# A change to a kernel

A Trainium2 kernel in raw Bass. Each change is traced through the code before it is run; then its result is given, and at the end why.

## The inputs

From the reference program:

~~~python
kernel_name = 'mk_gps_d1_gnn_r8_9b73bc'
~~~

The reference program's inputs, by name, type and shape:

~~~text
x: float32 [1250, 512]
src: int32 [21250]
dst: int32 [21250]
L0_gnn_gate_W: float32 [512, 4]
L0_gnn_gate_b: float32 [4]
L0_gnn_Wl: float32 [4, 2, 512, 512]
L0_gnn_bl: float32 [4, 2, 512]
L0_gnn_Wr: float32 [4, 2, 512, 512]
L0_mix_w_qkv: float32 [512, 1536]
L0_mix_w_out: float32 [512, 512]
L0_mix_b_out: float32 [512]
L0_ffn_gate_w: float32 [16, 512]
L0_ffn_expert_bias: float32 [16]
L0_ffn_shared_gate_up: float32 [1024, 512]
L0_ffn_shared_down: float32 [512, 512]
L0_ffn_expert_gate_up: float32 [16, 1024, 512]
L0_ffn_expert_down: float32 [16, 512, 512]
~~~

## The kernel

This version passes the check below. Parts that the changes do not touch are left out, as marked.

~~~python
import math
from contextlib import ExitStack
import concourse.bass as bass
from concourse import mybir
from concourse.alu_op_type import AluOpType as ALU
F32, F32R, BF16 = mybir.dt.float32, mybir.dt.float32r, mybir.dt.bfloat16
I16, I32, U32 = mybir.dt.int16, mybir.dt.int32, mybir.dt.uint32
ACT = mybir.ActivationFunctionType
AX = mybir.AxisListType
P = 128
N, D, E = 1250, 512, 21250
NT = math.ceil(N / P)
NP = NT * P
LAST = N - (NT - 1) * P
KD = D // P
# ... lines 16 to 31 left out
GE = 4
GSEL = 2
GTILES = (GSEL * N + GE * P) // P
# ... lines 35 to 37 left out
K2 = 2 * KD
# ... lines 39 to 54 left out
def program(nc, x, src, dst, gate_w, gate_b, wl, bl, wr, w_qkv, w_out, b_out, ffn_gate, ffn_bias,
# ... lines 56 to 60 left out
    size = {F32: 4, F32R: 4, BF16: 2, I16: 2, I32: 4, U32: 4}
    place = [0]
    def here(name, shape, dtype):
        n = size[dtype]
        for s in shape[1:]:
            n *= s
        t = at(name, shape, dtype, place[0])
        place[0] += (n + 31) // 32 * 32
        assert base + place[0] <= nc.sbuf_usable_end, (name, place[0])
        return t
# ... lines 71 to 112 left out
    idx8 = here("idx8", [P, NT, 8], U32)
# ... lines 114 to 143 left out
    agt = [here(f"agt{s}", [P, KD, P], F32R) for s in "HL"]
    owt = [here(f"owt{s}", [P, KD, P], F32R) for s in "HL"]
    assert place[0] <= R0
    GL = at("GL", [P, NT, D], F32R, X0 + NT * D * 4)
    XN_H = at("XN_H", [P, NT, D], F32R, R0)
    place[0] = R0
    GH = here("GH", [P, NT, D], F32R)
    AXT = here("AXT", [P, KD, NP], F32)
    W1R = at("W1R", [P, K2, D], F32, place[0] + K2 * D * 4)
    W1 = [here(f"W1{s}", [P, K2, D], F32R) for s in "HL"]
    W20 = place[0]
    W2R = at("W2R", [P, K2, D], F32, place[0] + K2 * D * 4)
    W2 = [here(f"W2{s}", [P, K2, D], F32R) for s in "HL"]
    tr = [here(f"tr{i}", [P, D], F32) for i in range(2)]
# ... lines 158 to 170 stand in the diff
    upper4 = here("upper4", [P, P], F32)
    ones4 = here("ones4", [P, P], F32)
    cnt4 = here("cnt4", [P, 6, GE], F32)
    cnt4_i = here("cnt4_i", [P, GE], I32)
    rank4 = here("rank4", [P, NT, GE], F32)
    tmp4 = here("tmp4", [P, NT, GE], F32)
    astage = [here(f"astage{i}", [P, AROW], F32) for i in range(2)]
    assert place[0] <= W20 + 2 * K2 * D * 4
    place[0] = X0 + NT * D * 4
    GUW = [here(f"GUW{s}", [P, 2, KD, GU], F32R) for s in "HL"]
    DNW = [here(f"DNW{s}", [P, 2, KD, D], F32R) for s in "HL"]
    raw = here("raw", [P, WB, D], F32)
    xg = here("xg", [P, ROW], F32)
# ... lines 184 to 189 left out
    meta = here("meta", [P, 2, 2], F32)
    y_gate = here("y_gate", [P, 1], F32)
    y_tok = here("y_tok", [P, 1], U32)
# ... lines 193 to 205 left out
    f8i = here("f8i", [P, NT, 8], U32)
# ... lines 207 to 210 left out
    pref = here("pref", [P, NT, NE], F32)
    tmp16 = here("tmp16", [P, NT, NE], F32)
    gsel = here("gsel", [P, TOPK, NT], F32)
    gsum = here("gsum", [P, 2, NT], F32)
    sl = here("sl", [P, TOPK, NT], F32)
    sl_u = here("sl_u", [P, TOPK, NT], U32)
    cnt = here("cnt", [P, 6, NE], F32)
    cnt_i = here("cnt_i", [P, NE], I32)
    live = here("live", [P, 4, NE], F32)
    io16p = here("io16p", [P, NE], F32)
    which = here("which", [P, 2, NE, NE], F32)
    upper = here("upper", [P, P], F32)
    ones2 = here("ones2", [P, P], F32)
# ... lines 224 to 230 stand in the diff
    ready = {n: sem(n) for n in (
        "x_zero", "edge_fill", "edge_in", "wqkv_in", "small_in", "consts", "chain", "pool_chain",
        "edge_keys", "edge_pe", "edge_bounds", "bounds_out", "xn_done", "var_done", "std_done",
        "xt_pe", "xt_done", "lg_pe", "ex_max", "ex_exp",
        "q_pe", "q_exp", "q_done", "k_pe", "k_exp", "k_done", "v_pe", "v_done", "kv_pe", "kv_done",
        "at_pe", "den_pe", "den_done", "at_factor", "at_whole", "at_h", "at_done", "wo_h", "wo_l", "o_pe", "o_done", "mix_setup",
        "hot_ready", "lhot_ready", "long_pe", "long_done", "at_ready", "win_pe", "win_done",
        "bias_added", "xn_h", "xn_l", "conv_done", "conv_l", "ag_low_pe", "ag_pe", "ag_inv", "ag_scaled", "ag_tpe", "ag_done",
        "gm_made", "gm_sel", "gm_rank", "gm_slots", "gs_fill", "gs_put", "gs_in",
        "ar_pe", "ar_h", "ar_d", "ar_made", "x_out", "w1_in", "w2_in", "w1_h", "w1_l", "w2_h", "w2_l", "b1_in", "b2_in",
        "hs_h", "hs_l", "l1_pe", "t_done", "gh_done", "gl_done",
        "ar_in", "ow_in", "cv_pe", "cv_h", "cv_d", "cv_l", "ag2_pe", "ag2_s", "agt_pe", "agt_h", "agt_l",
        "owt_pe", "owt_h", "owt_l", "pr_pe", "ep_read", "ep_done", "meta_ok", "g_chain", "g_idx", "y2_added",
# ... lines 244 to 252 left out
    S = ready
# ... lines 254 to 256 left out
    def wait_first(eng, name, value):
        eng.wait_ge(S[name], value)
        eng.sem_inc(S["waited"], 1)
    def tiles_of(eng, e):
        s = eng.value_load(gn_i[0:1, e:e + 1], min_val=e, max_val=GTILES - GE + e)
        n = eng.value_load(gn_i[0:1, GE + e:GE + e + 1], min_val=1, max_val=NT)
        return s, n
    def tiles_made(eng):
        s, n = tiles_of(eng, GE - 1)
        return eng.snap(s + n, min_val=GE, max_val=GTILES)
    def tile_counter(eng, name):
        count = eng.alloc_register(name)
        eng.reg_mov(count, 0)
        return count
    def tiles_before(eng, count, e):
        return eng.snap(count, min_val=e, max_val=GTILES - GE + e)
    def chosen_tiles(eng, count, e, n, tile, between=lambda: None):
        tile(tiles_before(eng, count, e), True)
        eng.reg_add(count, count, 1)
        between()
        with eng.If(n > 1):
            with eng.Fori(1, n):
                tile(eng.snap(count, min_val=e + 1, max_val=GTILES - GE + e), False)
                eng.reg_add(count, count, 1)
    def counts_banks():
        return [(B[5][:, :], 0, 4), (B[6][:, :], 4, 4), (B[7][:, 0:2 * P], 8, 2)]
    def routed_tile(eng, count):
        eng.reg_add(count, count, 1)
        return eng.snap(count, min_val=1, max_val=ROUTED + 1)
    def bank4(b):
        return B[b][:, :].rearrange("p (k n) -> p k n", k=KD)
# ... lines 288 to 307 left out
    def _(sp):
# ... lines 309 to 326 left out
        for t in range(NT, TILES + 1, per):
            n = min(per, TILES + 1 - t)
            sp.dma_start(slots[t * P:(t + n) * P, :].rearrange("(t p) c -> p t c", p=P),
                         fill[:, :].unsqueeze(1).to_broadcast([P, n, ROW])).then_inc(S["f_filled"], 16)
# ... lines 331 to 334 left out
            for k, t in ((0, wr), (KD, wl)):
                sp.dma_start(W1R[:, k:k + KD, :], t[e, 0].rearrange("(k p) n -> p k n", p=P)).then_inc(S["w1_in"], 16)
        def second_weights(e):
            for k, t in ((0, wr), (KD, wl)):
                sp.dma_start(W2R[:, k:k + KD, :], t[e, 1].rearrange("(k p) n -> p k n", p=P)).then_inc(S["w2_in"], 16)
        def row_bias(dest, e, m, name):
            sp.dma_start(dest[:, :], bl[e, m, :].partition_broadcast(P)).then_inc(S[name], 16)
        sp.wait_ge(S["o_pe"], NT)
        first_weights(0)
        sp.wait_ge(S["o_done"], NT)
        sp.dma_start(out[0:(NT - 1) * P, :].rearrange("(t p) d -> p t d", p=P), X[:, 0:NT - 1, :]).then_inc(S["x_out"], 16)
        sp.dma_start(out[(NT - 1) * P:N, :], X[0:LAST, NT - 1, :]).then_inc(S["x_out"], 16)
# ... lines 347 to 353 stand in the diff
            sp.dma_start(counts[i * P:(i + 1) * P, :], astage[i % 2][:, :]).then_inc(t_out[i % 2], 16)
        sp.wait_ge(S["gs_put"], 16 * NT * GSEL)
        sp.dma_start(gs[:, :, :], chosen_ids.rearrange("(t p) c -> p t c", p=P)).then_inc(S["gs_in"], 16)
# ... lines 357 to 362 stand in the diff
                        for t in t_out:
# ... lines 364 to 370 stand in the diff
                        wait_first(sp, "ep_read", s + 1)
                        row_bias(b2, e, 1, "b2_in")
            sp.wait_ge(S["l1_pe"], (e + 1) * NT)
            if e + 1 < GE:
                first_weights(e + 1)
                row_bias(b1, e + 1, 0, "b1_in")
        for r in range(WB // RB):
            w = sh_gu[r * RB * P:(r + 1) * RB * P, :] if r < 2 else sh_dn
            sp.dma_start(raw[:, r * RB:(r + 1) * RB, :], w.rearrange("(q p) d -> p q d", p=P)).then_inc(raw_in[r], 16)
        made = tiles_made(sp)
        wait_first(sp, "pr_pe", made)
        sp.dma_start(fg_raw[:, :], ffn_gate).then_inc(S["f_small"], 16)
# ... lines 383 to 388 stand in the diff
                         out[t0 * P:(t0 + X_TILES) * P, :].rearrange("(t p) d -> p t d", p=P)).then_inc(x_in[t0 // X_TILES], 16)
        sp.wait_ge(S["x_zero"], 2)
        sp.dma_start(X[0:LAST, NT - 1, :], out[(NT - 1) * P:N, :]).then_inc(x_in[-1], 16)
        def expert_at(j):
            return sp.value_load(nt_i[0:1, bass.ds(LIVE_OF + j, 1)], min_val=0, max_val=NE - 1)
        def raw_blocks(e, r):
            w = ex_gu[bass.ds(e, 1), r * RB * P:(r + 1) * RB * P, :] if r < 2 else ex_dn[bass.ds(e, 1)]
            sp.dma_start(raw[:, r * RB:(r + 1) * RB, :], w.rearrange("o (q p) d -> p (o q) d", p=P)).then_inc(raw_in[r], 16)
        tile_no = sp.alloc_register("sp_tile")
        sp.reg_mov(tile_no, NT - 1)
        def next_rows():
            g = sp.snap(tile_no, min_val=NT - 1, max_val=TILES - 1)
# ... lines 401 to 431 left out
    def _(pool):
        done = [0]
        def link(ins):
            done[0] += 1
            ins.then_inc(S["pool_chain"], 1)
            pool.wait_ge(S["pool_chain"], done[0])
# ... lines 438 to 444 left out
        link(pool.affine_select(out=ident[:, :], in_=ident[:, :], compare_op=ALU.not_equal, fill=1.0,
                                base=0, pattern=[[-1, P]], channel_multiplier=1))
        link(pool.memset(valid[:, :], 1.0))
        link(pool.affine_select(out=valid[:, :], in_=valid[:, :], compare_op=ALU.is_ge, fill=0.0,
                                base=N - 1, pattern=[[-P, NT]], channel_multiplier=-1))
# ... lines 450 to 471 left out
        link(pool.affine_select(out=heads[:, :, :], in_=heads[:, :, :], compare_op=ALU.is_ge, fill=0.0,
                                base=0, pattern=[[P, HP], [1, P]], channel_multiplier=-P // 2))
        link(pool.affine_select(out=heads[:, :, :], in_=heads[:, :, :], compare_op=ALU.is_ge, fill=0.0,
                                base=P // 2 - 1, pattern=[[-P, HP], [-1, P]], channel_multiplier=P // 2))
        pool.wait_ge(S["bounds_out"], 1)
        for h in range(HP):
            last = pool.tensor_copy(V[:, :, h, P:P + 1], valid[:, :].unsqueeze(2))
# ... lines 479 to 482 left out
        pool.tensor_tensor(X[:, :, :], X[:, :, :], bo[:, :].unsqueeze(1).to_broadcast([P, NT, D]), ALU.add)\
            .then_inc(S["bias_added"], 1)
        for i in range(NT):
            pool.wait_ge(S["xn_h"], i + 1)
            pool.tensor_tensor(XN_L[:, i, :], XN[:, i, :], XN_H[:, i, :].bitcast(F32), ALU.subtract).then_inc(S["xn_l"], 1)
# ... lines 488 to 490 left out
        pool.iota(padid[:, :], pattern=[[0, 16]], base=N, channel_multiplier=1)
        pool.memset(ones4[:, :], 1.0)
        pool.memset(yg[:, :], 0.0)
        link(pool.memset(upper4[:, :], 1.0))
        link(pool.affine_select(out=upper4[:, :], in_=upper4[:, :], compare_op=ALU.is_gt, fill=0.0,
                                base=0, pattern=[[1, P]], channel_multiplier=-1))
# ... lines 497 to 499 left out
        for i in range(NT):
            r = P if i < NT - 1 else LAST
            for k in range(GSEL):
                pool.indirect_dma_start(
                    out=chosen_ids, out_offset=bass.IndirectOffsetOnAxis(ap=sl4_u[0:r, k, i:i + 1], axis=0),
                    in_=nid[0:r, i, :], in_offset=None).then_inc(S["gs_put"], 16)
        pool.wait_ge(S["f_filled"], 16 * (1 + math.ceil((TILES + 1 - NT) / 8)))
        pool.indirect_dma_start(
            out=out, out_offset=bass.IndirectOffsetOnAxis(ap=padid[:, 0:1], axis=0),
            in_=yg[:, :], in_offset=None, compute_op=ALU.add).then_inc(S["y2_added"], 16)
        def take(which, g):
            pool.tensor_copy(idx[which][:, :], gs[:, bass.ds(g, 1), 0]).then_inc(S["g_idx"], 1)
        def row_counts():
            pool.indirect_dma_start(
                out=arow[:, :], out_offset=None, in_=counts,
                in_offset=bass.IndirectOffsetOnAxis(ap=idx[0][:, 0:1], axis=0)).then_inc(S["ar_in"], 16)
# ... lines 516 to 519 left out
        take(0, 0)
        pool.wait_ge(S["g_idx"], 1)
        row_counts()
        def add_chosen(g, taken):
            wait_first(pool, "ep_done", g + 1)
            take(2, g)
            wait_first(pool, "g_idx", taken)
            pool.indirect_dma_start(
                out=out, out_offset=bass.IndirectOffsetOnAxis(ap=idx[2][:, 0:1], axis=0),
                in_=yg[:, :], in_offset=None, compute_op=ALU.add).then_inc(S["y2_added"], 16)
        def own_rows(g, taken, stored=None):
            wait_first(pool, "owt_pe", g + 1)
            take(1, g)
            if stored is not None:
                for t in t_out:
                    pool.wait_ge(t, stored)
            wait_first(pool, "g_idx", taken)
            pool.indirect_dma_start(
# ... lines 538 to 564 stand in the diff
        for t in x_in:
            pool.wait_ge(t, 32)
        link(pool.memset(XR[:, :, D:ROW], 0.0))
        pool.memset(XR[:, :, GCOL + TOPK:GCOL + TOPK + 1], 1.0)
        pool.iota(XR[:, :, SCOL + TOPK], pattern=[[P, NT]], base=0, channel_multiplier=1, **imprecise)
        link(pool.iota(XR[:, :, TCOL], pattern=[[P, NT]], base=0, channel_multiplier=1, **imprecise))
        pool.sem_inc(S["f_consts"], 1)
        pool.iota(io16[:, :], pattern=[[1, NE]], base=0, channel_multiplier=0, **imprecise)
        pool.iota(io16p[:, :], pattern=[[1, NE]], base=1, channel_multiplier=0, **imprecise)
        pool.iota(slot[:, :], pattern=[[0, 1]], base=0, channel_multiplier=1, **imprecise)
        pool.memset(ones2[:, :], 1.0)
        link(pool.memset(upper[:, :], 1.0))
        link(pool.affine_select(out=upper[:, :], in_=upper[:, :], compare_op=ALU.is_gt, fill=0.0,
# ... lines 578 to 580 left out
        pool.iota(meta[:, :, 1], pattern=[[0, 2]], base=DUMP, channel_multiplier=1, **imprecise)
        pool.memset(nt_i[:, 0:1], NT)
        link(pool.memset(meta[:, :, 0], 0.0))
# ... lines 584 to 622 left out
    def _(act):
# ... lines 624 to 689 left out
        def counts_high(g):
            act.wait_ge(S["cv_pe"], g + 1)
            for bank, a, n in counts_banks()[0:2]:
                last = act.activation(conv[:, a:a + n, :], bank.rearrange("p (a n) -> p a n", n=P), ACT.Copy)
            last.then_inc(S["cv_h"], 1)
# ... lines 695 to 712 left out
            act.wait_ge(S["ag_pe"], i + 1)
            act.wait_ge(S["ag_inv"], i + 1)
            if i >= 2:
                act.wait_ge(S["ag_tpe"], i - 1)
            act.activation(tr[i % 2][:, :], B[3 + i % 2][:, :], ACT.Copy, scale=inv_nat[:, i:i + 1]).then_inc(S["ag_scaled"], 1)
            if i + 2 < NT:
                act.activation(aconv[i % 2][:, :, :], AT[:, :, cols(i + 2)], ACT.Copy).then_inc(S["conv_done"], 1)
        act.sem_inc(S["ag2_s"], 1)
        act.wait_ge(S["gm_slots"], 1)
        def own_high(g):
            act.wait_ge(S["owt_pe"], g + 2)
            act.activation(owt[0][:, :, :], bank4(4), ACT.Relu).then_inc(S["owt_h"], 1)
        def chosen_tile(g, first):
# ... lines 726 to 741 stand in the diff
                u = e * NT + i
                if u + 2 < GE * NT:
# ... lines 744 to 749 stand in the diff
                    counts_high(0)
            _, n = tiles_of(act, e)
            def next_weights():
# ... lines 753 to 758 stand in the diff
            act.activation(dest, bank4(PREP_BANKS[q % PRING]), ACT.Copy).then_inc(S["prep_h"], 1)
        act.wait_ge(S["var_done"], 2)
        act.activation(rstd[:, 1, :], rstd[:, 0, :], ACT.Sqrt).then_inc(S["std_done"], 1)
        act.preload_act_table(ACT.Sigmoid)
        def logits_out(i):
            act.wait_ge(S["f_lg"], i + 1)
            act.activation(lgT[:, cols(i)], B[5][0:NE, 0:P], ACT.Copy).then_inc(S["f_lgdone"], 1)
        for i in range(NT):
            act.wait_ge(S["xt_pe"], NT + i + 1)
            act.activation(xft[i % 2][:, :, :], bank4(i % 2), ACT.Copy).then_inc(S["xt_done"], 1)
            if i >= 1:
                logits_out(i - 1)
        logits_out(NT - 1)
        act.wait_ge(S["xt_tpe"], 1)
        act.activation(xt[0][:, :, :], bank4(2), ACT.Copy).then_inc(S["xt_h"], 1)
# ... lines 774 to 776 left out
        def xt_high(n):
            act.wait_ge(S["xt_tpe"], n)
            act.activation(xt[0][:, :, :], bank4(2), ACT.Copy).then_inc(S["xt_h"], 1)
# ... lines 780 to 787 left out
        def tile(e, first, shared_next=None):
            g = act.snap(tile_no, min_val=0, max_val=TILES - 1)
            par = (e + 1) & 1 if first else None
            def blocks(*qs):
                for q in qs if first else ():
# ... lines 793 to 797 left out
                    act.activation(dest.rearrange("p o k n -> p (o k) n"), bank4(PREP_BANKS[q % PRING]),
# ... lines 799 to 807 left out
            act.activation(ht[0][:, :, :], bank4(2), ACT.Copy).then_inc(S["ht_h"], 1)
# ... lines 809 to 813 left out
    def _(dve):
        done = [0]
        def link(ins):
            done[0] += 1
            ins.then_inc(S["chain"], 1)
            dve.wait_ge(S["chain"], done[0])
        def normalise(dest, round):
# ... lines 821 to 832 left out
            link(dve.tensor_tensor(rstd[:, 3, :], rstd[:, 2, :], rstd[:, 2, :], ALU.mult))
            link(dve.tensor_tensor(rstd[:, 3, :], rstd[:, 3, :], rstd[:, 0, :], ALU.mult))
            link(dve.tensor_scalar(rstd[:, 3, :], rstd[:, 3, :], -0.5, 1.5, ALU.mult, ALU.add))
            link(dve.tensor_tensor(rstd[:, 3, :], rstd[:, 3, :], rstd[:, 2, :], ALU.mult))
            for i in range(NT):
                dve.tensor_scalar(dest[:, i, 0:D], X[:, i, :], mv[:, i, 0:1], rstd[:, 3, i:i + 1],
                                  ALU.subtract, ALU.mult).then_inc(S["xn_done"], 1)
# ... lines 840 to 846 left out
        link(dve.scalar_tensor_tensor(e_f[:, :, 3, :], e_f[:, :, 2, :], float(KEY), e_f[:, :, 0, :],
                                      op0=ALU.mult, op1=ALU.add))
# ... lines 849 to 860 left out
        link(dve.scalar_tensor_tensor(ok[:, 2, :], ok[:, 0, :], win[:, 1:2], ok[:, 2, :], op0=ALU.is_lt, op1=ALU.mult))
        link(dve.tensor_tensor(ok[:, 0, :], ok[:, 2, :], it_t[:, 0, :], ALU.mult))
        link(dve.tensor_tensor(ok[:, 1, :], ok[:, 2, :], it_t[:, 1, :], ALU.mult))
        link(dve.tensor_reduce(lohi[:, 0:2], ok[:, 0:2, :], AX.X, ALU.max))
        link(dve.tensor_scalar(lohi[:, 2:3], lohi[:, 1:2], -1.0, 256.0, ALU.mult, ALU.add))
# ... lines 866 to 871 left out
        link(dve.tensor_tensor(row_d[:, :], row_f[:, 2 * NW:3 * NW], row_f[:, NW:2 * NW], ALU.subtract))
# ... lines 873 to 878 left out
        link(dve.tensor_tensor(lg[:, :, 0:GE], B[6][:, 0:NT * GE].rearrange("p (t e) -> p t e", e=GE),
                               gb[:, :].unsqueeze(1).to_broadcast([P, NT, GE]), ALU.add))
        link(dve.tensor_reduce(lt[:, 0, :], lg[:, :, 0:GE], AX.X, ALU.max))
        link(dve.tensor_tensor(lg[:, :, 0:GE], lg[:, :, 0:GE], lt[:, 0, :].unsqueeze(2).to_broadcast([P, NT, GE]),
                               ALU.subtract))
# ... lines 884 to 887 left out
        link(dve.tensor_tensor(lg[:, :, 0:GE], lg[:, :, 0:GE], lt[:, 2, :].unsqueeze(2).to_broadcast([P, NT, GE]),
                               ALU.mult))
# ... lines 890 to 896 left out
        for k in range(GSEL):
            link(dve.tensor_tensor(pick4[:, k, :, :], idxf[:, :, k:k + 1].to_broadcast([P, NT, GE]),
                                   io8[:, 0:GE].unsqueeze(1).to_broadcast([P, NT, GE]), ALU.is_equal))
        link(dve.tensor_tensor(M4[:, 0:NT, :], pick4[:, 0, :, :], pick4[:, 1, :, :], ALU.add))
        link(dve.tensor_tensor(coef[:, :, :], M4[:, 0:NT, :], lg[:, :, 0:GE], ALU.mult))
# ... lines 902 to 905 left out
        def one_hots(slot, v, tile_col, window):
            dve.tensor_scalar(low1[:, slot, v, :], iota_low[:, :], lowT[:, tile_col], None, ALU.is_equal)
            return dve.tensor_scalar(key1[:, slot, v, :], iota_key[:, :], keyT[:, tile_col],
                                     neg_win[:, window], ALU.subtract, ALU.is_equal)
# ... lines 910 to 937 left out
        def at_low(n):
            (c, w), h = CHUNKS[n // HP], n % HP
            dve.wait_ge(S["at_h"], n + 1)
            dve.tensor_tensor(QL[:, h, c:c + w], expo[n % 3][:, 0:w], QH[:, h, c:c + w].bitcast(F32), ALU.subtract)\
# ... lines 942 to 945 left out
        dve.tensor_tensor(WO[2][:, :, :], WO[0][:, :, :], WO[1][:, :, :].bitcast(F32), ALU.subtract).then_inc(S["wo_l"], 1)
        for n in range(12):
# ... lines 948 to 953 left out
            dve.tensor_tensor(r, B[n % 2][:, 0:w], r, ALU.mult).then_inc(S["at_whole"], 1)
# ... lines 955 to 964 left out
        link(dve.tensor_tensor(M4[:, 0:NT, :], M4[:, 0:NT, :], valid[:, :].unsqueeze(2).to_broadcast([P, NT, GE]), ALU.mult))
# ... lines 966 to 989 left out
        def low_counts(i):
            with dve.If(long > 0):
                dve.wait_ge(S["conv_done"], i + 1)
                dve.wait_ge(S["ag_low_pe"], i + 1)
                dve.tensor_tensor(aconv_low[:, :, :], AT[:, :, cols(i)], aconv[i % 2][:, :, :].bitcast(F32), ALU.subtract)\
                    .then_inc(S["conv_l"], 1)
        def rest(dest, source, high):
            return dve.tensor_tensor(dest, source, high.bitcast(F32), ALU.subtract)
        def w1_low(e, k):
            dve.wait_ge(S["w1_h"], e * K2 + k + 1)
            rest(W1[1][:, k, :], W1R[:, k, :], W1[0][:, k, :]).then_inc(S["w1_l"], 1)
        def w2_low(e, k):
            dve.wait_ge(S["w2_h"], e * K2 + k + 1)
            rest(W2[1][:, k, :], W2R[:, k, :], W2[0][:, k, :]).then_inc(S["w2_l"], 1)
        def rows_low(u):
            i = u % NT
            dve.wait_ge(S["hs_h"], u + 1)
            rest(hs[i % 2][1][:, :, :], XT[:, :, cols(i)], hs[i % 2][0][:, :, :])
            rest(hs[i % 2][3][:, :, :], AXT[:, :, cols(i)], hs[i % 2][2][:, :, :]).then_inc(S["hs_l"], 1)
        def rows_out(i):
            dve.wait_ge(S["ag_tpe"], i + 1)
            dve.tensor_copy(AXT[:, :, cols(i)], bank4(i % 2)).then_inc(S["ag_done"], 1)
        def chosen_slots():
# ... lines 1013 to 1019 left out
            link(dve.tensor_tensor_scan(cnt4[:, 3, :], cnt4[:, 2, :], cnt4[:, 1, :], 0.0, ALU.mult, ALU.add))
            link(dve.tensor_tensor(cnt4[:, 4, :], cnt4[:, 3, :], cnt4[:, 1, :], ALU.subtract))
            dve.tensor_copy(gn_i[:, 0:GE], cnt4[:, 4, :])
            dve.tensor_copy(gn_i[:, GE:2 * GE], cnt4[:, 1, :])
            link(dve.tensor_scalar(cnt4[:, 5, :], cnt4[:, 4, :], float(P), None, ALU.mult))
            link(dve.tensor_tensor(rank4[:, :, :], B[2][:, 0:NT * GE].rearrange("p (t e) -> p t e", e=GE),
                                   cnt4[:, 5, :].unsqueeze(1).to_broadcast([P, NT, GE]), ALU.add))
            for k in range(GSEL):
                link(dve.tensor_tensor(tmp4[:, :, :], rank4[:, :, :], pick4[:, k, :, :], ALU.mult))
# ... lines 1029 to 1049 left out
            link(dve.tensor_copy(rows[:, COEF:COEF + GE], coef[:, i, :]))
            dve.sem_inc(S["ar_made"], 1)
            if i >= 2:
                w1_low(0, i - 2)
            if i >= 1:
                rows_out(i - 1)
            if i == 4:
                chosen_slots()
        rows_low(0)
        rows_low(1)
        rows_out(NT - 1)
        dve.sem_inc(S["owt_l"], 1)
        dve.sem_inc(S["ep_read"], 1)
        dve.wait_ge(S["ar_in"], 16)
        dve.tensor_copy(metas[0][:, :], arow[:, INV:AROW]).then_inc(S["meta_ok"], 1)
        def counts_rest(g):
            dve.wait_ge(S["cv_pe"], g + 1)
            for bank, a, n in counts_banks()[2:3]:
                dve.tensor_copy(conv[:, a:a + n, :], bank.rearrange("p (a n) -> p a n", n=P)).then_inc(S["cv_d"], 1)
            with dve.If(long > 0):
                dve.wait_ge(S["cv_h"], g + 1)
                dve.wait_ge(S["cv_d"], g + 1)
# ... lines 1072 to 1085 stand in the diff
            for i in range(NT):
                u = e * NT + i
                dve.wait_ge(S["l1_pe"], u + 1)
                if i == 0:
                    dve.wait_ge(S["b1_in"], 16 * (e + 1))
                if u >= 2:
                    dve.wait_ge(t_out[i % 2], 16 * ((NT + u) // 2))
                    dve.wait_ge(S["gh_done"], u - 1)
                dve.tensor_tensor(tr[i % 2][:, :], B[2 - i % 2][:, :], b1[:, :], ALU.add).then_inc(S["t_done"], 1)
                if u + 2 < GE * NT:
                    rows_low(u + 2)
                dve.wait_ge(S["gh_done"], u + 1)
# ... lines 1098 to 1138 stand in the diff
            dve.wait_ge(S["prep_h"], q + 1)
            pair = [w[:, 0, :, cols(q)] for w in GUW] if q < GU // P else [w[:, 0, :, cols(q - GU // P)] for w in DNW]
            low_part(pair[1], pair[0], bank4(PREP_BANKS[q % PRING]), "prep_l")
        dve.wait_ge(S["fgt_pe"], 1)
        dve.tensor_copy(fgT[:, :, :], B[2][:, 0:KD * NE].rearrange("p (k e) -> p k e", e=NE)).then_inc(S["fgt_done"], 1)
        normalise(XR, 1)
        STEPS = 8
        def gates(n, c, shared=None):
            def row(c0, c1):
                return xg[:, c0:c1] if shared is None else XR[:, shared, c0:c1]
            def step(k, ins):
                ins.then_inc(S["t_chain"], 1)
                dve.wait_ge(S["t_chain"], c + k)
            if shared is None:
                dve.wait_ge(S["xg_in"], n * 16)
            step(1, dve.tensor_copy(y_gate[:, :], meta[:, 1, 0:1]))
            step(2, dve.tensor_copy(y_tok[:, :], meta[:, 1, 1:2]))
            step(3, dve.tensor_copy(meta[:, 1, :], meta[:, 0, :]))
            step(4, dve.tensor_copy(meta[:, 0, 1:2], row(TCOL, TCOL + 1)))
            step(5, dve.scalar_tensor_tensor(gprod[:, :], row(SCOL, SCOL + 4), slot[:, 0:1], row(GCOL, GCOL + 4),
                                             op0=ALU.is_equal, op1=ALU.mult))
            step(6, dve.tensor_scalar(slot[:, :], slot[:, :], float(P), None, ALU.add))
            step(7, dve.tensor_reduce(meta[:, 0, 0:1], gprod[:, :], AX.X, ALU.add))
# ... lines 1162 to 1165 left out
        low_part(xt[1][:, :, :], xt[0][:, :, :], bank4(2), "xt_l")
# ... lines 1167 to 1172 left out
        def tile(e, first, shared_next=None):
            g = dve.snap(tile_no, min_val=0, max_val=TILES - 1)
            par = (e + 1) & 1 if first else None
            def blocks(*qs):
                for q in qs if first else ():
# ... lines 1178 to 1180 left out
                    low_part(pair[1], pair[0], bank4(PREP_BANKS[q % PRING]), "prep_l")
            blocks(0, 1, 2)
            dve.wait_ge(S["sig_done"], g + 1)
            dve.tensor_tensor(ug[:, :], sig[:, :], B[0][:, :], ALU.mult).then_inc(S["t_chain"], 1)
# ... lines 1185 to 1187 left out
            dve.tensor_tensor(hid[:, :], ug[:, :], B[1][:, :], ALU.mult).then_inc(S["hid_done"], 1)
            blocks(7)
            dve.wait_ge(S["xt_h"], g + 2)
            low_part(xt[1][:, :, :], xt[0][:, :, :], bank4(2), "xt_l")
# ... lines 1192 to 1196 left out
            low_part(ht[1][:, :, :], ht[0][:, :, :], bank4(2), "ht_l")
            blocks(9, 10, 11)
            dve.reg_add(tile_no, tile_no, 1)
        def choose():
            dve.wait_ge(S["f_small"], 32)
            dve.wait_ge(S["f_aff"], 1)
            link(dve.tensor_tensor(score[:, :, :], aff[:, :, :], fb[:, :].unsqueeze(1).to_broadcast([P, NT, NE]), ALU.add))
# ... lines 1204 to 1210 left out
        def pick_gates():
            for k in range(TOPK):
                link(dve.tensor_tensor(pick[:, k, :, :], f8f[:, :, k:k + 1].to_broadcast([P, NT, NE]),
                                       io16[:, :].unsqueeze(1).to_broadcast([P, NT, NE]), ALU.is_equal))
                link(dve.tensor_tensor(tmp16[:, :, :], pick[:, k, :, :], aff[:, :, :], ALU.mult))
                link(dve.tensor_reduce(gsel[:, k, :], tmp16[:, :, :], AX.X, ALU.add))
        def count_picks():
# ... lines 1218 to 1221 left out
            for k in range(TOPK):
                link(dve.tensor_tensor(XR[:, :, GCOL + k], gsel[:, k, :], gsum[:, 1, :], ALU.mult))
            link(dve.tensor_tensor(tmp16[:, :, :], pick[:, 0, :, :], pick[:, 1, :, :], ALU.add))
            link(dve.tensor_tensor(tmp16[:, :, :], tmp16[:, :, :], pick[:, 2, :, :], ALU.add))
            link(dve.tensor_tensor(M[:, 0:NT, :], tmp16[:, :, :], valid[:, :].unsqueeze(2).to_broadcast([P, NT, NE]), ALU.mult))
# ... lines 1227 to 1231 left out
        def place():
# ... lines 1233 to 1239 left out
            link(dve.tensor_tensor_scan(cnt[:, 3, :], cnt[:, 2, :], cnt[:, 1, :], float(NT), ALU.mult, ALU.add))
            link(dve.tensor_tensor(cnt[:, 4, :], cnt[:, 3, :], cnt[:, 1, :], ALU.subtract))
            link(dve.tensor_scalar(cnt[:, 4, :], cnt[:, 4, :], float(P), None, ALU.mult))
            link(dve.tensor_scalar(live[:, 0, :], cnt[:, 1, :], 1.0, None, ALU.min))
            link(dve.tensor_tensor_scan(live[:, 1, :], cnt[:, 2, :], live[:, 0, :], 0.0, ALU.mult, ALU.add))
            link(dve.tensor_tensor(live[:, 2, :], live[:, 1, :], live[:, 0, :], ALU.mult))
            link(dve.tensor_tensor(which[:, 0, :, :], live[:, 2, :].unsqueeze(1).to_broadcast([P, NE, NE]),
                                   io16p[:, :].unsqueeze(2).to_broadcast([P, NE, NE]), ALU.is_equal))
            for m, (of, first) in enumerate(((cnt[:, 1, :], 1), (io16[:, :], LIVE_OF))):
                link(dve.tensor_tensor(which[:, 1, :, :], which[:, 0, :, :], of.unsqueeze(1).to_broadcast([P, NE, NE]), ALU.mult))
                link(dve.tensor_reduce(live[:, 3, :], which[:, 1, :, :], AX.X, ALU.add))
                link(dve.tensor_copy(nt_i[:, first:first + NE], live[:, 3, :]))
            link(dve.tensor_copy(nt_i[:, LIVE_N:LIVE_N + 1], live[:, 1, NE - 1:NE]))
            ranks = B[3][:, 0:NT * NE].rearrange("p (t e) -> p t e", e=NE)
            link(dve.tensor_tensor(score[:, :, :], ranks, cnt[:, 4, :].unsqueeze(1).to_broadcast([P, NT, NE]), ALU.add))
            for k in range(TOPK):
                link(dve.tensor_tensor(tmp16[:, :, :], score[:, :, :], pick[:, k, :, :], ALU.mult))
# ... lines 1257 to 1266 left out
    def _(pe):
# ... lines 1268 to 1288 left out
        for g, n in ((0, P), (1, ET - P)):
            pe.transpose(T[:, g, 0, 0:n], e_f[0:n, g, 3, :], ident[0:n, 0:n])
            pe.transpose(T[:, g, 1, 0:n], e_f[0:n, g, 1, :], ident[0:n, 0:n])
            for k in range(2):
                c = k * ET + g * P
                last = pe.matmul(B[3][0:NW, c:c + n], e_mm[0:n, g, k:k + 1].to_broadcast([n, NW]), ident[0:n, 0:n],
# ... lines 1295 to 1388 left out
        def count_rows(i):
            def one(counts, a, stop):
                bank, a0, _ = next(b for b in counts_banks() if b[1] <= a < b[1] + b[2])
# ... lines 1392 to 1444 left out
        def first_layer(e, i):
# ... lines 1446 to 1450 left out
            pe.wait_ge(S["hs_l"], u + 1)
            rows = hs[i % 2]
            for k in range(K2):
                if i == 0:
                    pe.wait_ge(S["w1_l"], e * K2 + k + 1)
                for n, (a, b) in enumerate(((0, 0), (0, 1), (1, 0))):
                    last = pe.matmul(B[2 - i % 2][:, :], rows[2 * (k // KD) + a][:, k % KD, :], W1[b][:, k, :],
                                     start=k == 0 and n == 0, stop=k == K2 - 1 and n == 2)
            last.then_inc(S["l1_pe"], 1)
        def second_layer(rows, k0, begun):
            for k in range(KD):
                for n, (a, b) in enumerate(((0, 0), (0, 1), (1, 0))):
# ... lines 1463 to 1478 stand in the diff
                last = pe.transpose(B[4][:, cols(k)], own[:, cols(k)], ident[:, :])
            last.then_inc(S["owt_pe"], 1)
        def counts_back(g):
            pe.wait_ge(S["ar_in"], g * 16 + 16)
            for a in range(NT):
                bank, a0, _ = next(b for b in counts_banks() if b[1] <= a < b[1] + b[2])
                last = pe.transpose(bank[:, cols(a - a0)], arow[:, cols(a)], ident[:, :])
            last.then_inc(S["cv_pe"], 1)
        count = tile_counter(pe, "pe_chosen")
        for e in range(GE):
            _, n = tiles_of(pe, e)
# ... lines 1490 to 1496 stand in the diff
            def chosen_tile(g, first):
                pe.wait_ge(S["cv_h"], g + 1)
                pe.wait_ge(S["cv_d"], g + 1)
                pe.wait_ge(S["ag2_s"], g + 1)
                if first:
                    pe.wait_ge(S["t_done"], e * NT + NT - 1)
                def rows_there(a):
                    if first:
                        pe.wait_ge(S["gl_done"], e * NT + a + 1)
                summed(B[2][:, :], conv, GH, GL, between=rows_there, parts=range(NT - 1))
                with pe.If(long > 0):
                    pe.wait_ge(S["gl_done"], e * NT + NT)
# ... lines 1509 to 1531 stand in the diff
            last.then_inc(S["prep_pe"], 1)
        def logits(i):
            if i == 0:
                pe.wait_ge(S["fgt_done"], 1)
            pe.wait_ge(S["xt_done"], NT + i + 1)
            if i >= 1:
                pe.wait_ge(S["f_lgdone"], i)
            product(B[5][0:NE, 0:P], [(fgT[:, k, :], xft[i % 2][:, k, :]) for k in range(KD)])\
                .then_inc(S["f_lg"], 1)
        def shared_block(q):
            if q % RB == 0:
                pe.wait_ge(raw_in[q // RB], 16)
# ... lines 1544 to 1546 left out
        wait_first(pe, "cv_h", last_tile + 2)
        wait_first(pe, "cv_d", last_tile + 2)
        with pe.If(long > 0):
            wait_first(pe, "cv_l", last_tile + 2)
# ... lines 1551 to 1590 left out
        def down(g, after=lambda k: None):
# ... lines 1592 to 1597 left out
        def tile(e, first, shared_next=None):
            g = pe.snap(tile_no, min_val=0, max_val=TILES - 1)
            par = e & 1
            def block(q):
                if first:
# ... lines 1603 to 1638 left out
def kernel(**inputs):
# ... lines 1640 to 1644 left out
    for name in _INS:
        a = np.ascontiguousarray(inputs[name])
        arrays[f"in_{name}"] = a
        args.append(nc.dram_tensor(f"in_{name}", a.shape, mybir.dt.from_np(a.dtype), kind="ExternalInput").ap())
    args.append(nc.dram_tensor("out_rows", (N + P, D), F32, kind="ExternalOutput").ap())
# ... lines 1650 to 1652 left out
~~~

## The check

Each version is built for the chip and then run in the instruction-level simulator with its race detector on. The run must end, and the outputs must be finite and agree with the reference within bounds. A version can fail by a data race, a semaphore race, a deadlock, NaN or inf, wrong values, a read of memory that it has not written, or a refusal by the build. The simulator fills memory that was never written with NaN and refuses most reads of bytes that still belong to an earlier tile.

## Change 1, to the kernel above

~~~diff
--- before.py
+++ after.py
@@ -158,13 +158,13 @@
     b1 = here("b1", [P, D], F32)
     b2 = here("b2", [P, D], F32)
     yg = here("yg", [P, D], F32)
-    metas = [here(f"meta{s}", [P, 16], F32) for s in "BC"]
+    metas = [here(f"meta{s}", [P, 16], F32) for s in "BCD"]
     idx = [here(f"idx{s}", [P, 1], U32) for s in "AOY"]
     sl4 = here("sl4", [P, GSEL, NT], F32)
     sl4_u = here("sl4_u", [P, GSEL, NT], U32)
     nid = here("nid", [P, NT, 16], U32)
     padid = here("padid", [P, 16], U32)
-    gs = here("gs", [P, GTILES + 1, 16], U32)
+    gs = here("gs", [P, GTILES + 2, 16], U32)
     place[0] = W20
     aconv = [here(f"aconv{i}", [P, NT, P], F32R) for i in range(2)]
     aconv_low = here("aconv_low", [P, NT, P], F32R)
@@ -224,7 +224,7 @@
     B = [ctx.enter_context(nc.psum_tensor(f"B{i}", [P, 512], F32)) for i in range(8)]
     counts = nc.dram_tensor("counts", [ROWS, AROW], F32, kind="Internal").ap()
     hidden = nc.dram_tensor("hidden", [ROWS, D], F32, kind="Internal").ap()
-    chosen_ids = nc.dram_tensor("chosen_ids", [(GTILES + 1) * P, 16], U32, kind="Internal").ap()
+    chosen_ids = nc.dram_tensor("chosen_ids", [(GTILES + 2) * P, 16], U32, kind="Internal").ap()
     slots = nc.dram_tensor("slots", [(TILES + 1) * P, ROW], F32, kind="Internal").ap()
     def sem(name):
         return ctx.enter_context(nc.semaphore(name))
@@ -347,7 +347,7 @@
         sp.wait_ge(S["gm_made"], 1)
         row_bias(b1, 0, 0, "b1_in")
         row_bias(b2, 0, 1, "b2_in")
-        sp.dma_start(chosen_ids.rearrange("(t p) c -> p t c", p=P), padid[:, :].unsqueeze(1).to_broadcast([P, GTILES + 1, 16]))\
+        sp.dma_start(chosen_ids.rearrange("(t p) c -> p t c", p=P), padid[:, :].unsqueeze(1).to_broadcast([P, GTILES + 2, 16]))\
             .then_inc(S["gs_fill"], 16)
         for i in range(NT):
             sp.wait_ge(S["ar_made"], i + 1)
@@ -357,6 +357,9 @@
         for e in range(GE):
             for i in range(NT):
                 sp.wait_ge(S["t_done"], e * NT + i + 1)
+                if i == 0 and e > 0:
+                    s, _ = tiles_of(sp, e)
+                    wait_first(sp, "ow_in", s * 16)
                 sp.dma_start(hidden[i * P:(i + 1) * P, :], tr[i % 2][:, :]).then_inc(t_out[i % 2], 16)
                 if i == 0:
                     if e == 0:
@@ -364,7 +367,6 @@
                             sp.wait_ge(t, 16 * NT // 2)
                         sp.wait_ge(S["ag_pe"], NT)
                     else:
-                        s, _ = tiles_of(sp, e)
                         sp.wait_ge(S["pr_pe"], s)
                     second_weights(e)
                     if e > 0:
@@ -383,6 +385,7 @@
         sp.dma_start(fb[:, :], ffn_bias.partition_broadcast(P)).then_inc(S["f_small"], 16)
         for name in ("cv_h", "cv_d", "meta_ok"):
             sp.wait_ge(S[name], made + 1)
+        wait_first(sp, "ar_in", made * 16 + 32)
         wait_first(sp, "y2_added", made * 16 + 16)
         for t0 in range(0, NT - 1, X_TILES):
             sp.dma_start(X[:, t0:t0 + X_TILES, :],
@@ -538,27 +541,32 @@
                 out=own[:, :], out_offset=None, in_=hidden,
                 in_offset=bass.IndirectOffsetOnAxis(ap=idx[1][:, 0:1], axis=0)).then_inc(S["ow_in"], 16)
         def next_counts(g, taken):
-            pool.wait_ge(S["cv_pe"], g + 1)
-            wait_first(pool, "meta_ok", g + 1)
-            take(0, g + 1)
+            pool.wait_ge(S["cv_pe"], g + 2)
+            wait_first(pool, "meta_ok", g + 2)
+            take(0, g + 2)
             wait_first(pool, "g_idx", taken)
             row_counts()
+        pool.wait_ge(S["cv_pe"], 1)
+        pool.wait_ge(S["meta_ok"], 1)
+        take(0, 1)
+        pool.wait_ge(S["g_idx"], 2)
+        row_counts()
         count = tile_counter(pool, "pool_chosen")
         for e in range(GE):
             _, n = tiles_of(pool, e)
             g = tiles_before(pool, count, e)
-            next_counts(g, g * 3 + 2)
-            own_rows(g, g * 3 + 3, (e + 2) * 16 * NT // 2)
+            next_counts(g, g * 3 + 3)
+            own_rows(g, g * 3 + 4, (e + 2) * 16 * NT // 2)
             pool.reg_add(count, count, 1)
             with pool.If(n > 1):
                 with pool.Fori(1, n):
                     g = pool.snap(count, min_val=e + 1, max_val=GTILES - GE + e)
-                    own_rows(g, g * 3 + 1)
                     next_counts(g, g * 3 + 2)
-                    add_chosen(g - 1, g * 3 + 3)
+                    own_rows(g, g * 3 + 3)
+                    add_chosen(g - 1, g * 3 + 4)
                     pool.reg_add(count, count, 1)
             g = tiles_before(pool, count, e + 1)
-            add_chosen(g - 1, g * 3 + 1)
+            add_chosen(g - 1, g * 3 + 2)
         wait_first(pool, "y2_added", tiles_made(pool) * 16 + 16)
         link(pool.memset(X[96:P, NT - 1, :], 0.0))
         pool.sem_inc(S["x_zero"], 1)
@@ -726,16 +734,11 @@
             act.wait_ge(S["ag2_pe"], g + 1)
             act.wait_ge(S["meta_ok"], g + 1)
             act.activation(agr[:, :], B[2][:, :], ACT.Copy, scale=metas[0][:, 0:1]).then_inc(S["ag2_s"], 1)
-            if first:
-                counts_high(g + 1)
-            else:
-                own_high(g)
+            counts_high(g + 1)
+            if not first:
+                own_high(g - 1)
             act.wait_ge(S["agt_pe"], g + 1)
             act.activation(agt[0][:, :, :], bank4(3), ACT.Copy).then_inc(S["agt_h"], 1)
-            if first:
-                own_high(g)
-            else:
-                counts_high(g + 1)
         count = tile_counter(act, "act_chosen")
         for e in range(GE):
             for i in range(NT):
@@ -744,6 +747,8 @@
                     rows_high(u + 2)
                 act.wait_ge(S["t_done"], u + 1)
                 act.activation(GH[:, i, :], tr[i % 2][:, :], ACT.Relu).then_inc(S["gh_done"], 1)
+                if e > 0 and i == 0:
+                    own_high(tiles_before(act, count, e) - 1)
                 for k in W2_AFTER.get(i, ()):
                     w2_high(e, k)
                 if i == NT - 3 and e == 0:
@@ -753,6 +758,7 @@
                 for k in range(K2 if e + 1 < GE else 0):
                     w1_high(e + 1, k)
             chosen_tiles(act, count, e, n, chosen_tile, next_weights)
+        own_high(tiles_before(act, count, GE) - 1)
         for q in range(WB):
             act.wait_ge(S["prep_pe"], q + 1)
             dest = GUW[0][:, 0, :, cols(q)] if q < GU // P else DNW[0][:, 0, :, cols(q - GU // P)]
@@ -1072,14 +1078,17 @@
                 for bank, a, n in counts_banks():
                     last = rest(conv_low[:, a:a + n, :], bank.rearrange("p (a n) -> p a n", n=P), conv[:, a:a + n, :])
                 last.then_inc(S["cv_l"], 1)
-        def epilogue(g, e):
+        def own_low(g):
+            dve.wait_ge(S["owt_h"], g + 1)
+            dve.scalar_tensor_tensor(owt[1][:, :, :], bank4(4), 0.0, owt[0][:, :, :].bitcast(F32),
+                                     op0=ALU.max, op1=ALU.subtract).then_inc(S["owt_l"], 1)
+        def epilogue(g, e, meta_at):
             dve.wait_ge(S["pr_pe"], g + 1)
             dve.wait_ge(S["y2_added"], g * 16 + 16)
             dve.wait_ge(S["b2_in"], 16 * (e + 1))
             dve.tensor_tensor(yg[:, :], B[0][:, :], b2[:, :], ALU.add).then_inc(S["ep_read"], 1)
             dve.wait_ge(S["ep_read"], g + 2)
-            dve.wait_ge(S["g_chain"], g + 1)
-            dve.tensor_scalar(yg[:, :], yg[:, :], 0.0, metas[1][:, 1 + e:2 + e], ALU.max, ALU.mult).then_inc(S["ep_done"], 1)
+            dve.tensor_scalar(yg[:, :], yg[:, :], 0.0, metas[meta_at][:, 1 + e:2 + e], ALU.max, ALU.mult).then_inc(S["ep_done"], 1)
         count = tile_counter(dve, "dve_chosen")
         for e in range(GE):
             _, n = tiles_of(dve, e)
@@ -1098,41 +1107,34 @@
                 dve.scalar_tensor_tensor(GL[:, i, :], tr[i % 2][:, :], 0.0, GH[:, i, :].bitcast(F32),
                                          op0=ALU.max, op1=ALU.subtract).then_inc(S["gl_done"], 1)
                 if e > 0 and i == 0:
-                    epilogue(tiles_before(dve, count, e) - 1, e - 1)
+                    own_low(tiles_before(dve, count, e) - 1)
+                    epilogue(tiles_before(dve, count, e) - 1, e - 1, 1)
                 for k in W2_AFTER.get(i, ()):
                     w2_low(e, k)
                 if i == NT - 3 and e == 0:
                     counts_rest(0)
-            def own_low(g):
-                dve.wait_ge(S["owt_h"], g + 1)
-                dve.scalar_tensor_tensor(owt[1][:, :, :], bank4(4), 0.0, owt[0][:, :, :].bitcast(F32),
-                                         op0=ALU.max, op1=ALU.subtract).then_inc(S["owt_l"], 1)
             def chosen_tile(g, first):
-                if first:
-                    counts_rest(g + 1)
-                else:
-                    own_low(g)
-                    epilogue(g - 1, e)
-                dve.wait_ge(S["agt_h"], g + 1)
-                rest(agt[1][:, :, :], bank4(3), agt[0][:, :, :]).then_inc(S["agt_l"], 1)
-                if first:
-                    own_low(g)
-                else:
-                    counts_rest(g + 1)
-                if first and e == 0:
-                    pass
-                else:
-                    dve.wait_ge(S["ep_done"], g)
+                counts_rest(g + 1)
+                dve.tensor_copy(metas[2][:, :], metas[1][:, :]).then_inc(S["g_chain"], 1)
+                dve.wait_ge(S["g_chain"], g * 2 + 1)
                 dve.tensor_copy(metas[1][:, :], metas[0][:, :]).then_inc(S["g_chain"], 1)
-                dve.wait_ge(S["g_chain"], g + 1)
+                dve.wait_ge(S["g_chain"], g * 2 + 2)
                 dve.wait_ge(S["ag2_s"], g + 2)
                 dve.wait_ge(S["ar_in"], g * 16 + 32)
                 dve.tensor_copy(metas[0][:, :], arow[:, INV:AROW]).then_inc(S["meta_ok"], 1)
+                if not first:
+                    own_low(g - 1)
+                dve.wait_ge(S["agt_h"], g + 1)
+                rest(agt[1][:, :, :], bank4(3), agt[0][:, :, :]).then_inc(S["agt_l"], 1)
+                if not first:
+                    epilogue(g - 1, e, 2)
+                    dve.wait_ge(S["ep_done"], g)
             def next_weights():
                 for k in range(K2 if e + 1 < GE else 0):
                     w1_low(e + 1, k)
             chosen_tiles(dve, count, e, n, chosen_tile, next_weights)
-        epilogue(tiles_before(dve, count, GE) - 1, GE - 1)
+        own_low(tiles_before(dve, count, GE) - 1)
+        epilogue(tiles_before(dve, count, GE) - 1, GE - 1, 1)
         def low_part(dest_l, dest_h, bank, done_sem):
             return dve.tensor_tensor(dest_l, bank, dest_h.bitcast(F32), ALU.subtract).then_inc(S[done_sem], 1)
         for q in range(WB):
@@ -1463,16 +1465,14 @@
                     last = pe.matmul(B[0][:, :], rows[a][:, k, :], W2[b][:, k0 + k, :], start=not begun and k == 0 and n == 0,
                                      stop=begun and k == KD - 1 and n == 2, skip_group_check=True)
             return last
-        def own_product(g, e, first):
-            if first:
-                pe.wait_ge(S["w2_l"], e * K2 + KD)
-            pe.wait_ge(S["ep_read"], g + 1)
-            pe.wait_ge(S["owt_l"], g + 2)
-            second_layer(owt, 0, False)
         def summed_product(g, e):
             pe.wait_ge(S["w2_l"], e * K2 + K2)
+            pe.wait_ge(S["ep_read"], g + 1)
             pe.wait_ge(S["agt_l"], g + 1)
-            second_layer(agt, KD, True).then_inc(S["pr_pe"], 1)
+            second_layer(agt, KD, False)
+        def own_product(g):
+            pe.wait_ge(S["owt_l"], g + 2)
+            second_layer(owt, 0, True).then_inc(S["pr_pe"], 1)
         def own_transposed(g):
             pe.wait_ge(S["ow_in"], g * 16 + 16)
             for k in range(KD):
@@ -1490,7 +1490,9 @@
             for i in range(NT):
                 first_layer(e, i)
                 if i == 0 and e > 0:
+                    own_transposed(tiles_before(pe, count, e) - 1)
                     summed_product(tiles_before(pe, count, e) - 1, e - 1)
+                    own_product(tiles_before(pe, count, e) - 1)
                 if i == NT - 3 and e == 0:
                     pe.wait_ge(S["ar_made"], NT)
                     counts_back(0)
@@ -1509,23 +1511,21 @@
                     pe.wait_ge(S["cv_l"], g + 1)
                     low_summed(B[2][:, :], conv_low, GH)
                 summed(B[2][:, :], conv, GH, GL, begun=True, between=rows_there, parts=(NT - 1,)).then_inc(S["ag2_pe"], 1)
-                if first:
-                    counts_back(g + 1)
-                else:
-                    own_transposed(g)
+                counts_back(g + 1)
+                if not first:
+                    own_transposed(g - 1)
                     summed_product(g - 1, e)
                 pe.wait_ge(S["ag2_s"], g + 2)
                 for k in range(KD):
                     last = pe.transpose(B[3][:, cols(k)], agr[:, cols(k)], ident[:, :])
                 last.then_inc(S["agt_pe"], 1)
-                if first:
-                    own_transposed(g)
-                else:
-                    counts_back(g + 1)
-                own_product(g, e, first)
+                if not first:
+                    own_product(g - 1)
             chosen_tiles(pe, count, e, n, chosen_tile)
         last_tile = tiles_before(pe, count, GE) - 1
+        own_transposed(last_tile)
         summed_product(last_tile, GE - 1)
+        own_product(last_tile)
         def weight_block(q):
             for k in range(KD):
                 last = pe.transpose(B[PREP_BANKS[q % PRING]][:, cols(k)], raw[:, q, cols(k)], ident[:, :])
~~~

### Trace

1. The hunks, in order.
- `metas` gets a third tile `metaD` ([P, 16] F32). `gs` grows to `GTILES + 2` columns.
- `chosen_ids` grows to `GTILES + 2` tiles, and the `padid` fill follows (`gs_fill`).
- SP: a new `ow_in >= s*16` wait before the first `hidden` store of expert e > 0, with `tiles_of` moved up. A new `ar_in >= made*16 + 32` wait at the end.
- Pool: a second prelude gather into `arow`. `next_counts` fetches tile g+2 and now precedes `own_rows`. New `g_idx` targets.
- ACT: `counts_high(g+1)` always; `own_high` lags one tile (B4, `owt[0]`), with extra calls at i == 0 and at the end.
- DVE: `own_low` lags one tile, `epilogue` takes `meta_at`, two `g_chain` copies per tile, and the `ep_done` wait moves.
- PE: `summed_product` opens the B0 group; `own_product` closes it and increments `pr_pe`; `own_transposed` lags one tile.

2. Sizes. GTILES = (2·1250 + 4·128)//128 = 3012//128 = 23. The largest g is 22, so `take(0, g + 2)` reads column 24 of 25, in bounds. All 25 tiles are filled from `padid` and loaded by the `gs_in` DMA. SBUF grows by 64 B for `gs` and 64 B for `metaD`. The total cannot be formed from the printed lines.

3. Do the `g_idx` targets match the takes? The prelude leaves 2.
- g = 0, first: `next_counts` gives 3 = 0·3+3, and `own_rows` gives 4.
- g = 1 in the loop: 5, 6, 7 = 3+2, 3+3, 3+4.
- With n = 2 the tail has g = 2, and the take gives 8 = 6+2.
- The next expert starts at g = 2 with 9 = 6+3.
- With n = 1 the tail gives 5 = 3+2.

Every target equals the running count.

4. `arow` and `idx[0]`. The gather for g+2 waits for `cv_pe >= g+2` and `meta_ok >= g+2`. These come from `counts_back(g+1)` and from the DVE copy `metas[0] <- arow[:, INV:AROW]`, the two readers of tile g+1's rows. Both readers wait for `ar_in >= g*16 + 32`, and the next 16 cannot start before both finish, so one gather is in flight at a time. The prelude does the same with values 1 and 1. There are 2 + made gathers in all, which matches SP's `made * 16 + 32`.

5. Is there a cycle? Take tile g, not first.
- PE `counts_back(g+1)` needs the gather issued in pool trip g−1.
- `own_transposed(g-1)` needs `ow_in >= g*16`, also from trip g−1.
- Pool `own_rows(g)` needs `owt_pe >= g+1`. The initial increment of `owt_pe` is in lines left out; with it, this is `own_transposed(g-1)`.
- `add_chosen(g-1)` needs `ep_done >= g`. That follows `pr_pe >= g`, `owt_l >= g+1` and `owt_h >= g`, all produced in tile g without further pool work.

At an expert boundary the pool issues `own_rows(last)` before blocking in `add_chosen(last)`. PE, ACT and DVE then finish `last` at i == 0 of the next expert. SP's `ow_in >= s*16` is met by that same gather. Each wait points backwards.

6. `hidden`. Tile 0 of the new expert is stored only after `ow_in >= s*16`, when all s gathers have landed. Gather s waits for the `stored` value on `t_out`, so it cannot fill that count early.

7. PSUM and operand reuse. The Trainium skill, "PSUM — Partial Sum Buffer", states that matmuls start and complete in program order, so an increment on a later matmul covers earlier ones.
- B0: `summed_product(g)` has `start` on its first matmul and waits for `ep_read >= g+1`, after the epilogue's read of g−1. `own_product(g)` accumulates, and the transposes between them target B3, so B0's written-bits survive.
- B4: `own_transposed(g)` follows `own_product(g-1)`, which waited for `owt_l >= g+1`, and `own_low` itself waited on `owt_h`.
- `owt`: `own_high(g)` waits for `owt_pe >= g+2`, issued after `own_product(g-1)`.
- B3 and `agt`: `summed_product(g-1)` waits for `agt_l >= g` and precedes the transposes of tile g.
- B5 to B7: `cv_h`, `cv_d` (and `cv_l` when long) at g+1 are waited for before `counts_back(g+1)`.
- W2: the dropped `w2_l >= e*K2 + KD` wait is covered by `e*K2 + K2` in `summed_product`. The reload still waits for `pr_pe >= s`, now the last W2 reader.

8. Values in `metas`. Entering tile g, `metas[0]` holds g and `metas[1]` holds g−1. After the copies `metas[2]` = g−1, `metas[1]` = g and `metas[0]` = g+1. So `epilogue(g - 1, e, 2)` and the boundary `epilogue(last, …, 1)` both pick the right row. The read of `metas[0]` is ordered after its write through `meta_ok`, the pool gather, `ar_in` and `cv_pe >= g+2` in `counts_rest`.

9. Who writes `metas[1]` before the new copy first reads it? At e = 0, g = 0, after `counts_rest(1)`, the next instruction is `dve.tensor_copy(metas[2][:, :], metas[1][:, :])`, with no condition on `first` or e. Before it, the only printed write to any `metas` tile is `dve.tensor_copy(metas[0][:, :], arow[:, INV:AROW])`. The only printed write to `metas[1]` is the copy that comes after, behind `g_chain >= 1`. In the old code that write was the first access to `metaC`, and every read followed it. The diff adds no memset. The 64 bytes per partition of `metaC` lie in the region restarted by `place[0] = R0`, so at that point they are either never written or still belong to an earlier tensor. The copied value is never consumed, since tile 1 overwrites `metas[2]` before the first `meta_at = 2` epilogue, but the read itself executes.

10. The moved `ep_done` wait. For non-first tiles, `dve.wait_ge(S["ep_done"], g)` orders the epilogue's read of `metas[2]` before the next overwrite. For a first tile with e > 0 the old wait is gone: the boundary epilogue reads `metas[1]`, and tile s rewrites it with only the `g_chain` wait on a later DVE instruction in between. This is a possible same-engine write-after-read report, reachable no earlier than e = 1.

11. The extra last gather into `arow` is awaited by SP before the X reloads. Where `arow` lies, and who reuses its bytes, is in lines left out.

12. Weighing. Counts, bounds, bank hand-overs and progress close in steps 2 to 8. Step 10 is only possible and comes an expert later. Step 9 happens on every schedule, at the first chosen tile of expert 0, and all engines reach that point. The forecast is that the run stops at the copy `metas[2] <- metas[1]`, a read of memory not yet written under that name.

Verdict before the run: it reads memory that it has not written, or goes out of bounds (chance of passing: 14 in 100).

### Result

The version read memory that it had not written, or went out of bounds.

~~~text
RuntimeError: Attempt to read data for sbuf tensor metaC_143 (id: 100) accessed memory that's potentially conflicting with
  - key1_99 (line 60, 
~~~

## Trying a fix

Step 9 found it: the message's `metaC_143` is `metas[1]`, first read under bytes of `key1_99`; the message is cut after line 60. A repair must skip that copy on first tiles yet keep its `g_chain` count. Step 10's dropped `ep_done` order returns there.

~~~diff
--- before.py
+++ after.py
@@ -1116,5 +1116,10 @@
             def chosen_tile(g, first):
                 counts_rest(g + 1)
-                dve.tensor_copy(metas[2][:, :], metas[1][:, :]).then_inc(S["g_chain"], 1)
+                if first:
+                    if e > 0:
+                        dve.wait_ge(S["ep_done"], g)
+                    dve.sem_inc(S["g_chain"], 1)
+                else:
+                    dve.tensor_copy(metas[2][:, :], metas[1][:, :]).then_inc(S["g_chain"], 1)
                 dve.wait_ge(S["g_chain"], g * 2 + 1)
                 dve.tensor_copy(metas[1][:, :], metas[0][:, :]).then_inc(S["g_chain"], 1)
~~~

The first access to `metas[1]` is again a write, and `metas[2]` is written in each non-first tile before its only reader. Both branches add one to `g_chain`, so `g * 2 + 1` and `g * 2 + 2` hold. The restored wait follows the boundary epilogue, which already supplies count g, so no cycle arises. No space is added. The remaining risk is a fault hidden behind the first, in the lagged hand-overs or the extra gather into `arow`. Chance of passing: 77 in 100.

The patched version passed the check.

The run passed in the simulator, not on a chip. Skipping the copy cures the early read. The tries' "must skip that copy on first tiles" is false: only tile 0 lacked a written source, and a write to `metas[1]` before the loop would also do. The restored `ep_done` wait adds order that the code does not need. First tiles give up only an unused copy.

## Why change 1 failed

The deciding rule is the check's, and the message reports it: most reads of bytes that still belong to an earlier tile are refused, and this copy's is one. Before the change, the first access to `metas[1]` was the write from `metas[0]`, and `epilogue` read it behind `g_chain >= g + 1`. By the code only the checker objects: the stale value was never consumed. A chip was not run.

The trace in hindsight. Step 9 decided it; the message adds that the bytes belonged to `key1`. Step 10 is false in "only the `g_chain` wait on a later DVE instruction in between": trips i = 1 to 9 lie between the boundary epilogue and the rewrite of `metas[1]`, each waiting on `gh_done`, which follows a later DVE `t_done`, and `counts_rest` waits too. The patched version puts the `ep_done` wait back, so its pass does not test that point. The counts in steps 2 to 4 hold (GTILES 23, column 24 of 25, 2 + made gathers). Step 5 (initial `owt_pe` increment), step 11 (`arow` reuse) and step 2's space total rested on left-out lines; the patched version settles them for the build and simulator only.

To carry over. When a change adds a read of an SBUF buffer or moves one earlier, as a longer chain of shift copies does, trace the first trip and check that the buffer has been written under its own name before the read, even where the value read is never used.
